# A change to a kernel

A Trainium2 kernel in Tile for eight cores. Each change is traced through the code before it is run; then its result is given, and at the end why.

## The inputs

From the reference program:

~~~python
kernel_name = 'mk_macaron_d1_jaxref_r8_b7d470'
_drawn_inputs = setup_float32
def setup_float32(seed: int=0):
    np.random.seed(seed)
    _w = jnp.asarray
    def _L0_attn_setup():
        import jax, jax.numpy as jnp
        import numpy as np
        B, T, C = (4, 512, 128)
        H = 16
        D = C // H
        W_SCALE = 0.02
        key = jax.random.key(0)
        ks = jax.random.split(key, 9)
        inp = {'x': jax.random.normal(ks[0], (B, T, C), dtype=jnp.float32)}
        for i, nm in enumerate(['q', 'k', 'v', 'o']):
            inp[f'W{nm}'] = jax.random.normal(ks[1 + i], (C, C), dtype=jnp.float32) * W_SCALE
            inp[f'b{nm}'] = jnp.zeros((C,), dtype=jnp.float32)
        return inp
    _L0_attn_in = _L0_attn_setup()
    def _L0_ffn_setup():
        import jax, jax.numpy as jnp
        import numpy as np
        E = 8
        K = 2
        CAP_FACTOR = 1.0
        key = jax.random.key(0)
        k0, k1, k2, k3 = jax.random.split(key, 4)
        B, S, M, H = (4, 256, 128, 512)
        x = jax.random.normal(k0, (B, S, M), jnp.float32)
        wg = jax.random.normal(k1, (M, E), jnp.float32) * 0.02
        w1 = jax.random.normal(k2, (E, M, H), jnp.float32) * 0.02
        b1 = jnp.zeros((E, H), jnp.float32)
        w2 = jax.random.normal(k3, (E, H, M), jnp.float32) * 0.02
        b2 = jnp.zeros((E, M), jnp.float32)
        return {'x': x, 'wg': wg, 'w1': w1, 'b1': b1, 'w2': w2, 'b2': b2}
    _L0_ffn_in = _L0_ffn_setup()
    _d = {'L0_attn_x': _L0_attn_in['x'], 'L0_attn_Wq': _L0_attn_in['Wq'], 'L0_attn_bq': _L0_attn_in['bq'], 'L0_attn_Wk': _L0_attn_in['Wk'], 'L0_attn_bk': _L0_attn_in['bk'], 'L0_attn_Wv': _L0_attn_in['Wv'], 'L0_attn_bv': _L0_attn_in['bv'], 'L0_attn_Wo': _L0_attn_in['Wo'], 'L0_attn_bo': _L0_attn_in['bo'], 'L0_ffn_wg': _L0_ffn_in['wg'], 'L0_ffn_w1': _L0_ffn_in['w1'], 'L0_ffn_b1': _L0_ffn_in['b1'], 'L0_ffn_w2': _L0_ffn_in['w2'], 'L0_ffn_b2': _L0_ffn_in['b2']}
    _x0 = _d['L0_attn_x']
    _d['L0_attn_x'] = jax.random.normal(jax.random.fold_in(jax.random.key(0), 1), (8, 512, 128), dtype=_x0.dtype)
    del _x0
    return _d
def setup_float32(seed=0):
    import zlib
    import numpy as np
    out = dict(_drawn_inputs(seed))
    spreads = {'L0_attn_bq': (0.0, 2.0),
     'L0_attn_bk': (0.0, 2.0),
     'L0_attn_bv': (0.0, 0.369),
     'L0_attn_bo': (0.0, 0.1),
     'L0_ffn_b1': (0.0, 0.381),
     'L0_ffn_b2': (0.0, 0.1)}
    factors = {'L0_attn_Wq': 37.826, 'L0_attn_Wk': 23.844, 'L0_attn_Wv': 8.0}
    for name, (base, spread) in spreads.items():
        noise = np.random.default_rng([zlib.crc32(name.encode()), seed]).standard_normal(out[name].shape)
        drawn = base * np.exp(spread * noise) if base else spread * noise
        out[name] = jnp.asarray(drawn.astype(out[name].dtype))
    for name, factor in factors.items():
        out[name] = (out[name] * factor).astype(out[name].dtype)
    return out
def setup_inputs():
    return {k: jnp.asarray(v).astype(jnp.bfloat16) for k, v in setup_float32(0).items()}
~~~

## The kernel

This version passes the check below.

~~~python
import ml_dtypes
import numpy as np
import concourse.bass as bass
from concourse import mybir
from concourse.kernels.custom_comms.mesh import tile_mesh_allgather_device
BF = mybir.dt.bfloat16
F32 = mybir.dt.float32
ALU = mybir.AluOpType
ACTF = mybir.ActivationFunctionType
AX = mybir.AxisListType
GROUPS = [list(range(8))]
CAP = 1024.0
def input_shard_spec():
    return {"L0_attn_x": (("core_a", "core_b", "hbm"), None, None)}
def bc(ap, axis, n):
    a = ap.unsqueeze(axis)
    shape = list(a.shape)
    shape[axis] = n
    return a.to_broadcast(shape)
def kernel(tc, ins, outs):
    nc = tc.nc
    x, out = ins["L0_attn_x"], outs[0]
    p = np.arange(128)
    ident = np.eye(128)
    lstr = (p[:, None] < p[None, :]).astype(np.float64)
    blk16 = ((p[:, None] // 8) == np.arange(16)[None, :]).astype(np.float64)
    bmask = ((p[:, None] // 8) == (p[None, :] // 8)).astype(np.float64)
    fold = np.eye(128)
    fold[127, :] = -1.0
    fold[:, 127] = 0.0
    ctab = nc.inline_tensor(
        np.concatenate([ident, fold, lstr, bmask, blk16], 1).astype(ml_dtypes.bfloat16), name="ctab"
    )
    lt = np.zeros((8, 8, 128), np.float32)
    for me in range(8):
        lt[me, :me, :] = 1.0
    ltab = nc.inline_tensor(lt.astype(ml_dtypes.bfloat16), name="ltab")
    with (
        tc.sbuf_pool(name="const", bufs=1) as cp,
        tc.sbuf_pool(name="work", bufs=1) as wp,
        tc.sbuf_pool(name="hp", bufs=6) as hp,
        tc.sbuf_pool(name="prp", bufs=4) as prp,
        tc.psum_pool(name="pu", bufs=4) as pu,
        tc.psum_pool(name="py", bufs=2) as py,
        tc.psum_pool(name="pm", bufs=2) as pm,
    ):
        x_bf = cp.tile([128, 4, 128], BF, name="x_bf")
        xr = x[:, :, :].rearrange("b (p j) c -> p (b j) c", p=128)
        ct = cp.tile([128, 528], BF, name="ct")
        wg = cp.tile([128, 8], BF, name="wg")
        w1r = cp.tile([128, 8, 512], BF, name="w1r")
        w1b = cp.tile([128, 8, 512], BF, name="w1b")
        w1 = cp.tile([128, 8, 512], BF, name="w1")
        w2 = cp.tile([128, 8, 4, 128], BF, name="w2")
        wraw = cp.tile([128, 4, 128], BF, name="wraw")
        w1v = ins["L0_ffn_w1"][:, :, :].rearrange("e c h -> c e h")
        w2v = ins["L0_ffn_w2"][:, :, :].rearrange("e (p k) c -> p e k c", k=4)
        nc.sync.dma_start(out=x_bf[:, 0:2, :], in_=xr[:, 0:2, :])
        nc.scalar.dma_start(out=x_bf[:, 2:4, :], in_=xr[:, 2:4, :])
        nc.sync.dma_start(out=ct[:], in_=ctab[:, :])
        nc.scalar.dma_start(out=wg[:], in_=ins["L0_ffn_wg"][:, :])
        nc.gpsimd.dma_start(out=w1[127:128, :, :], in_=ins["L0_ffn_b1"][:, :].unsqueeze(0))
        nc.scalar.preload_act_table_set("natural_log_exp_and_others")
        def load_w1b(e):
            src = ins["L0_ffn_w1"][e, 127, :].unsqueeze(0).to_broadcast([127, 512])
            nc.sync.dma_start(out=w1b[0:127, e, :], in_=src)
        def load_w1(a, b):
            nc.sync.dma_start(out=w1r[:, a:b, :], in_=w1v[:, a:b, :])
        load_w1(0, 1)
        load_w1(1, 2)
        idn, fld, lst, bm, b16 = ct[:, 0:128], ct[:, 128:256], ct[:, 256:384], ct[:, 384:512], ct[:, 512:528]
        pid = nc.gpsimd.partition_id()
        lme = cp.tile([128, 128], BF, name="lme")
        b2s = cp.tile([128, 128], BF, name="b2s")
        nc.vector.memset(lme[:], 0.0)
        nc.vector.memset(b2s[:], 0.0)
        nc.gpsimd.dma_start(out=lme[0:8, :], in_=ltab[bass.ds(pid, 1), :, :].rearrange("o r p -> (o r) p"))
        nc.gpsimd.dma_start(out=b2s[0:8, :], in_=ins["L0_ffn_b2"][:, :])
        load_w1(2, 3)
        load_w1b(2)
        load_w1(3, 4)
        nc.sync.dma_start(out=w2[:, 0:2, :, :], in_=w2v[:, 0:2, :, :])
        load_w1(4, 5)
        load_w1b(4)
        nc.sync.dma_start(out=w2[:, 2:3, :, :], in_=w2v[:, 2:3, :, :])
        bkv = cp.tile([128, 256], BF, name="bkv")
        bq2 = cp.tile([128, 128], BF, name="bq2")
        bo = cp.tile([128, 128], BF, name="bo")
        def bias_rows():
            for t in (bkv, bq2, bo):
                nc.gpsimd.memset(t[:], 0.0)
            nc.gpsimd.memset(bkv[0:2, 0:128], 1.0)
            nc.gpsimd.memset(bq2[0:2, :], 1.0)
            nc.sync.dma_start(out=bkv[0:1, 0:128], in_=ins["L0_attn_bk"][:].unsqueeze(0))
            nc.sync.dma_start(out=bkv[0:1, 128:256], in_=ins["L0_attn_bv"][:].unsqueeze(0))
            nc.sync.dma_start(out=bq2[0:1, :], in_=ins["L0_attn_bq"][:].unsqueeze(0))
            nc.sync.dma_start(out=bo[0:1, :], in_=ins["L0_attn_bo"][:].unsqueeze(0))
        def late_loads():
            nc.vector.memset(w1r[0:1, 5, 0:2], 0.0)
            load_w1(5, 6)
            load_w1b(5)
            nc.sync.dma_start(out=w2[:, 3:4, :, :], in_=w2v[:, 3:4, :, :])
            load_w1(6, 7)
            load_w1b(6)
            nc.sync.dma_start(out=w2[:, 4:5, :, :], in_=w2v[:, 4:5, :, :])
            load_w1(7, 8)
            load_w1b(7)
            nc.sync.dma_start(out=w2[:, 5:6, :, :], in_=w2v[:, 5:6, :, :])
            nc.sync.dma_start(out=w2[:, 6:8, :, :], in_=w2v[:, 6:8, :, :])
            for i, n in enumerate("qkvo"):
                nc.sync.dma_start(out=wraw[:, i, :], in_=ins["L0_attn_W" + n][:, :])
        junk = cp.tile([128, 512], BF, name="junk")
        nc.vector.memset(junk[:], 1.0)
        epsr = cp.tile([1, 8], BF, name="epsr")
        for e in range(8):
            nc.vector.memset(epsr[:, e : e + 1], -1e-7 * e)
        e127 = cp.tile([1, 128], BF, name="e127")
        nc.vector.memset(e127[:], 0.0)
        nc.vector.memset(e127[:, 127:128], 1.0)
        epst = cp.tile([128, 1], F32, name="epst")
        nc.vector.memset(epst[:], 1e-5)
        neg1 = cp.tile([128, 1], F32, name="neg1")
        nc.vector.memset(neg1[:], -1.0)
        H0, H1 = slice(0, 2), slice(2, 4)
        G3, Q2, Q3 = slice(0, 3), slice(2, 3), slice(3, 4)
        UNITS = [(js, e) for js in (H0, Q2, Q3) for e in range(8)]
        xnf = []
        for i in range(2):
            t = wp.tile([128, 4, 128], BF, name="xnf%d" % i)
            nc.vector.memset(t[:, :, 127:128], 1.0)
            xnf.append(t)
        class Norm:
            def __init__(self, xin, xn, tg, ncol):
                self.xin, self.xn, self.tg, self.ncol = xin, xn, tg, ncol
                self.st = wp.tile([128, 4, 6], F32, name="st" + tg)
                self.mv = wp.tile([128, 4, 2], F32, name="mv" + tg)
                self.lg = wp.tile([128, 4], F32, name="lg" + tg)
                self.rs = wp.tile([128, 4], F32, name="rs" + tg)
                self.xt = wp.tile([128, 4, 128], BF, name="xt" + tg)
            def moments(self, js, src=None):
                for j in range(js.start, js.stop):
                    nc.vector.bn_stats(self.st[:, j, :], self.xin[:, j, :] if src is None else src[:, j - js.start, :])
            def aggregate(self, js):
                for j in range(js.start, js.stop):
                    nc.vector.bn_aggr(self.mv[:, j, :], self.st[:, j, :])
            def scales(self, js):
                self.aggregate(js)
                self.log(js)
                self.power(js)
            def log(self, js):
                nc.scalar.activation(self.lg[:, js], self.mv[:, js, 1], ACTF.Ln, bias=epst[:])
            def power(self, js):
                nc.scalar.activation(self.rs[:, js], self.lg[:, js], ACTF.Exp, scale=-0.5)
            def stats(self, js, src=None):
                self.moments(js, src)
                self.scales(js)
            def normalise(self, js, src=None):
                for j in range(js.start, js.stop):
                    x_j = self.xin[:, j, 0 : self.ncol] if src is None else src[:, j - js.start, 0 : self.ncol]
                    nc.vector.tensor_scalar(
                        self.xn[:, j, 0 : self.ncol], x_j,
                        self.mv[:, j, 0:1], self.rs[:, j : j + 1], ALU.subtract, ALU.mult,
                    )
            def transpose(self, js, on_act=False):
                n = js.stop - js.start
                tp = pm.tile([128, n, 128], BF, name="tp", tag="m")
                for j in range(js.start, js.stop):
                    nc.tensor.transpose(tp[:, j - js.start, :], self.xn[:, j, :], idn)
                if on_act:
                    nc.scalar.activation(self.xt[:, js, :], tp[:], ACTF.Copy)
                else:
                    nc.vector.tensor_copy(self.xt[:, js, :], tp[:])
            def apply(self, js, on_act=False):
                self.normalise(js)
                self.transpose(js, on_act)
        class Ffn:
            def __init__(self, xin, nrm, tg, res, pooled):
                self.xin, self.xt, self.tg, self.res = xin, nrm.xt, tg, res
                self.w1k = w1[:].rearrange("c e (p k) -> c e k p", k=4)
                self.hs = {}
                self.pooled = pooled
                self.ys = {}
                self.mx = wp.tile([128, 4, 8], F32, name="mx" + tg)
                self.acc = wp.tile([128, 4, 128], F32, name="acc" + tg)
                self.lps = None
                self.every = wp.tile([128, 32], BF, name="every" + tg)
                self.Gb = wp.tile([128, 4, 128], BF, name="Gb" + tg)
                nc.gpsimd.memset(self.every[:], 0.0)
                nc.gpsimd.memset(self.Gb[:], 0.0)
            def logits(self, js, top=True):
                if self.lps is None:
                    self.lps = pm.tile([128, 4, 8], F32, name="lps" + self.tg, tag="m")
                for j in range(js.start, js.stop):
                    nc.tensor.matmul(self.lps[:, j, :], lhsT=self.xt[:, j, :], rhs=wgf[:, 0:8], start=True, stop=False)
                    nc.tensor.matmul(self.lps[:, j, :], lhsT=self.xt[:, j, :], rhs=wgf[:, 8:16], start=False, stop=True)
                if top:
                    self.top2(js)
            def top2(self, js):
                for j in range(js.start, js.stop):
                    nc.vector.max(self.mx[:, j, :], self.lps[:, j, :])
            def onehots(self):
                tg, mx = self.tg, self.mx
                M = wp.tile([128, 4, 2, 8], BF, name="M" + tg)
                self.M = M
                self.d = wp.tile([128, 4], F32, name="d" + tg)
                nc.vector.tensor_tensor(M[:], bc(self.lps[:], 2, 2), bc(mx[:, :, 0:2], 3, 8), ALU.is_equal)
                Mf = M[:].rearrange("p j k e -> p j (k e)")
                self.Mf = Mf
                nc.vector.tensor_tensor(self.d[:], mx[:, :, 1], mx[:, :, 0], ALU.subtract)
            def counts(self):
                tg, Mf = self.tg, self.Mf
                cps = pm.tile([128, 2, 16], F32, name="cps", tag="m")
                for i in range(2):
                    nc.tensor.matmul(cps[:], lhsT=junk[:, 0:128], rhs=Mf[:, 2 * i : 2 * i + 2, :], start=(i == 0), stop=(i == 1))
                cnt = wp.tile([1, 32], BF, name="cnt" + tg)
                nc.vector.tensor_copy(cnt[:], cps[0:1].rearrange("p i f -> p (i f)"))
                self.cnt = cnt
                every = self.every[0:8, :]
                with tc.collective(replica_groups=GROUPS, shared_outs=[every], sems=1) as cc:
                    (recv,) = cc.sems
                    inc = cc.remote_dma_broadcast_einops(
                        every, cnt[:], remote_sem=recv, repeat="R p f -> S (R p) f"
                    )
                    cc.wait_inc(recv, inc, acquire=[every])
            def ratio(self):
                tg, mx = self.tg, self.mx
                self.ex = wp.tile([128, 4], F32, name="ex" + tg)
                nc.scalar.activation(self.ex[:], self.d[:], ACTF.Exp)
            def weights(self):
                tg, d, ex = self.tg, self.d, self.ex
                g = wp.tile([128, 4, 2], F32, name="g" + tg)
                nc.vector.tensor_scalar(d[:], ex[:], 1.0, 2.0, ALU.add, ALU.mult)
                nc.vector.reciprocal(g[:, :, 0], d[:])
                nc.vector.tensor_tensor(g[:, :, 1], g[:, :, 0], ex[:], ALU.mult)
                self.MG = wp.tile([128, 4, 2, 8], F32, name="MG" + tg)
                nc.vector.tensor_tensor(self.MG[:], self.M[:], bc(g[:], 3, 8), ALU.mult)
            def positions(self):
                Mf = self.Mf
                self.pos = pm.tile([128, 4, 16], F32, name="pos", tag="m")
                for j in range(4):
                    nc.tensor.matmul(self.pos[:], lhsT=lst, rhs=bc(Mf[:, j, :], 1, 4), start=(j == 0), stop=False)
                for j in range(3):
                    nc.tensor.matmul(self.pos[:, j + 1 : 4, :], lhsT=idn, rhs=bc(Mf[:, j, :], 1, 3 - j), start=False, stop=False)
            def gates(self):
                tg, every, pos = self.tg, self.every, self.pos
                for i in range(2):
                    nc.tensor.matmul(pos[:], lhsT=lme[:], rhs=bc(every[:, 16 * i : 16 * i + 16], 1, 4), start=False, stop=False)
                    nc.tensor.matmul(
                        pos[:, :, 8:16], lhsT=junk[:, 0:128], rhs=bc(every[:, 16 * i : 16 * i + 8], 1, 4), start=False, stop=(i == 1)
                    )
                V = wp.tile([128, 4, 16], F32, name="V" + tg)
                nc.vector.scalar_tensor_tensor(
                    V[:], pos[:], CAP, self.MG[:].rearrange("p j k e -> p j (k e)"), ALU.is_lt, ALU.mult
                )
                self.G = wp.tile([128, 4, 8], F32, name="G" + tg)
                nc.vector.tensor_tensor(self.G[:], V[:, :, 0:8], V[:, :, 8:16], ALU.add)
                nc.vector.tensor_tensor(self.Gb[:, :, 0:8], V[:, :, 0:8], V[:, :, 8:16], ALU.add)
            def bias2a(self):
                gtp = pm.tile([128, 4, 128], F32, name="gtp", tag="m")
                for j in range(4):
                    nc.tensor.matmul(gtp[:, j, :], lhsT=self.Gb[:, j, :], rhs=idn, start=True, stop=True)
                self.gt = wp.tile([128, 4, 128], BF, name="gt" + self.tg)
                nc.scalar.activation(self.gt[:], gtp[:], ACTF.Copy)
            def bias2b(self):
                bps = pm.tile([128, 4, 128], F32, name="bps", tag="m")
                for j in range(4):
                    nc.tensor.matmul(bps[:, j, :], lhsT=self.gt[:, j, :], rhs=b2s[:], start=True, stop=True)
                nc.vector.tensor_tensor(self.acc[:, H0, :], bps[:, H0, :], self.acc[:, H0, :], ALU.add)
                nc.vector.tensor_tensor(self.acc[:, H1, :], bps[:, H1, :], self.xin[:, H1, :], ALU.add)
            def up(self, u, between=None):
                js, e = UNITS[u]
                n = js.stop - js.start
                h = hp.tile([128, 4, 128 * n], BF, name="h", tag="h")
                self.hs[u] = h
                rhs = self.xt[:, js, :].rearrange("c j t -> c (j t)")
                kk = 4 // n
                for a in range(n):
                    ps = pu.tile([128, kk, 128 * n], F32, name="ups", tag="u")
                    for k in range(kk):
                        nc.tensor.matmul(ps[:, k, :], lhsT=self.w1k[:, e, kk * a + k, :], rhs=rhs, start=True, stop=True)
                    nc.scalar.activation(h[:, kk * a : kk * a + kk, :], ps[:], ACTF.Relu)
                    if a == 0 and between is not None:
                        between()
            def down(self, u):
                js, e = UNITS[u]
                n = js.stop - js.start
                y = py.tile([128, n, 128], F32, name="y", tag="y")
                self.ys[u] = y
                for j in range(n):
                    for k in range(4):
                        nc.tensor.matmul(
                            y[:, j, :], lhsT=self.hs[u][:, k, 128 * j : 128 * j + 128], rhs=w2[:, e, k, :],
                            start=(k == 0), stop=(k == 3),
                        )
            def combine(self, u):
                js, e = UNITS[u]
                n = js.stop - js.start
                y = self.ys[u]
                if u not in self.pooled:
                    for i in range(n):
                        j = js.start + i
                        nc.vector.scalar_tensor_tensor(
                            (self.res if e == 7 else self.acc)[:, j, :], y[:, i, :], self.G[:, j, e : e + 1],
                            (self.xin if u == 0 else self.acc)[:, j, :], ALU.mult, ALU.add,
                        )
                else:
                    pr = prp.tile([128, n, 128], F32, name="pr", tag="pr")
                    nc.vector.tensor_tensor(pr[:], y[:], bc(self.G[:, js, e], 2, 128), ALU.mult)
                    nc.gpsimd.tensor_tensor(self.acc[:, js, :], self.acc[:, js, :], pr[:], ALU.add)
            def run(self, n0, nd, hook):
                done = 0
                def lower(upto):
                    nonlocal done
                    while done < 24 and done <= upto:
                        if done >= nd:
                            self.down(done)
                        if done == 2:
                            self.bias2b()
                        self.combine(done)
                        hook("down", done)
                        if done == 0:
                            self.bias2a()
                        done += 1
                self.gates()
                for u in range(n0, 24):
                    self.up(u)
                    hook("up", u)
                    lower(min(u - 2 if u < 9 or u > 21 else u - 3, done + 1))
                hook("last", 23)
                lower(23)
        ENG = {mybir.EngineType.SP, mybir.EngineType.PE, mybir.EngineType.Activation, mybir.EngineType.DVE}
        with tc.manual_schedule(engines=ENG):
            def keep_warm(n):
                warm = py.tile([128, 512], F32, name="warm", tag="y")
                for i in range(n):
                    nc.tensor.matmul(warm[:], lhsT=junk[:, 0:128], rhs=junk[:], start=True, stop=True)
            def tick_over(n):
                warm = py.tile([128, 512], F32, name="warm", tag="y")
                for i in range(n):
                    nc.tensor.matmul(warm[:, 0:128], lhsT=junk[:, 0:128], rhs=junk[:, 0:128], start=True, stop=True)
            keep_warm(6)
            n1 = Norm(x_bf, xnf[0], "1", 127)
            n1.stats(H0)
            n1.stats(H1)
            wgp = pu.tile([128, 8], F32, name="wgp", tag="u")
            nc.tensor.matmul(wgp[:], lhsT=e127[:], rhs=epsr[:], start=True, stop=False)
            nc.tensor.matmul(wgp[:], lhsT=fld, rhs=wg[:], start=False, stop=True)
            wgf = cp.tile([128, 16], BF, name="wgf")
            x1 = wp.tile([128, 4, 128], F32, name="x1")
            f1 = Ffn(x_bf, n1, "1", x1, (2, 3, 4, 5))
            def fold_w1(e, on_act, pool=pu, tag="u"):
                wps = pool.tile([128, 512], F32, name="wps", tag=tag)
                nc.tensor.matmul(wps[:], lhsT=fld, rhs=w1r[:, e, :], start=True, stop=True)
                if on_act:
                    nc.scalar.activation(w1[0:127, e, :], wps[0:127, :], ACTF.Copy)
                else:
                    nc.vector.tensor_copy(w1[0:127, e, :], wps[0:127, :])
            def sub_w1(e, eng):
                eng.tensor_tensor(w1[0:127, e, :], w1r[0:127, e, :], w1b[0:127, e, :], ALU.subtract)
            n1.normalise(H0)
            nc.vector.tensor_copy(wgf[:, 0:8], wgp[:])
            n1.normalise(H1)
            nc.vector.tensor_tensor(wgf[:, 8:16], wgp[:], wgf[:, 0:8], ALU.subtract)
            fold_w1(0, True)
            n1.transpose(H0)
            n1.transpose(H1)
            fold_w1(1, False)
            sub_w1(2, nc.gpsimd)
            f1.logits(H0, False)
            f1.up(0)
            f1.logits(H1, False)
            f1.top2(slice(0, 4))
            f1.onehots()
            late_loads()
            f1.up(1, f1.ratio)
            f1.counts()
            bias_rows()
            fold_w1(3, False, py, "y")
            sub_w1(4, nc.gpsimd)
            f1.weights()
            f1.positions()
            f1.up(2)
            f1.down(0)
            f1.down(1)
            xn2 = wp.tile([128, 4, 128], BF, name="xn2")
            n2 = Norm(x1, xn2, "2", 128)
            xt2 = n2.xt
            fq = wp.tile([128, 512], BF, name="fq")
            eq = wp.tile([128, 512], F32, name="eq")
            rq = wp.tile([128, 512], F32, name="rq")
            fk = wp.tile([128, 4, 128], BF, name="fk")
            ek = wp.tile([128, 4, 128], F32, name="ek")
            rk = wp.tile([128, 4, 128], F32, name="rk")
            vv = wp.tile([128, 4, 144], BF, name="vv")
            nc.gpsimd.memset(vv[:, :, 128:144], 1.0)
            wt = cp.tile([128, 4, 128], BF, name="wt")
            def prep_attn():
                wps = pm.tile([128, 4, 128], BF, name="wtp", tag="m")
                for i in range(4):
                    nc.tensor.transpose(wps[:, i, :], wraw[:, i, :], idn)
                nc.vector.tensor_copy(wt[:], wps[:])
            kq = {}
            def project(js):
                n = js.stop - js.start
                alone = n == 1
                if alone:
                    both = pu.tile([128, 2, 128], F32, name="kq", tag="u")
                    kp, qp = both[:, 0:1, :], both[:, 1:2, :]
                    vp = py.tile([128, 1, 128], F32, name="v", tag="y")[:]
                else:
                    kp, vp, qp = (pu.tile([128, n, 128], F32, name="kvq", tag="u")[:] for i in range(3))
                qf = qp.rearrange("c j t -> c (j t)")
                kq[js.start] = kp, vp, qf
                def bias(w, y):
                    for i in range(n):
                        nc.tensor.matmul(
                            y[:, i, :], lhsT=junk[:, 0:128], rhs=bkv[:, 128 * w - 128 : 128 * w], start=(i == 0), stop=False
                        )
                def rows(w, y, last=True):
                    for i in range(n):
                        nc.tensor.matmul(
                            y[:, i, :], lhsT=xt2[:, js.start + i, :], rhs=wt[:, w, :], start=False, stop=last and i == n - 1
                        )
                def bias_q():
                    nc.tensor.matmul(qf, lhsT=bq2[:], rhs=junk[:, 0 : 128 * n], start=not alone, stop=False)
                def rows_q():
                    nc.tensor.matmul(
                        qf, lhsT=wt[:, 0, :], rhs=xt2[:, js, :].rearrange("c j t -> c (j t)"), start=False, stop=True
                    )
                if alone:
                    bias(1, kp)
                    bias_q()
                    bias(2, vp)
                    yield
                    rows(1, kp, False)
                    rows_q()
                    rows(2, vp)
                else:
                    bias(1, kp)
                    rows(1, kp)
                    bias_q()
                    rows_q()
                    yield
                    bias(2, vp)
                    rows(2, vp)
                yield
            def phi_k1(js):
                kp, vp, qp = kq[js.start]
                nc.vector.tensor_scalar(rk[:, js, :], kp, 1.0, None, ALU.min)
            def phi_ke(js):
                nc.scalar.activation(ek[:, js, :], rk[:, js, :], ACTF.Exp, bias=neg1[:])
            def phi_k2(js):
                nc.vector.tensor_tensor(fk[:, js, :], ek[:, js, :], kq[js.start][0], ALU.max)
            def copy_v(js):
                nc.scalar.activation(vv[:, js, 0:128], kq[js.start][1], ACTF.Copy)
            def phi_q1(js):
                ts = slice(128 * js.start, 128 * js.stop)
                nc.vector.tensor_scalar(rq[:, ts], kq[js.start][2], 1.0, None, ALU.min)
            def phi_qe(js):
                ts = slice(128 * js.start, 128 * js.stop)
                nc.scalar.activation(eq[:, ts], rq[:, ts], ACTF.Exp, bias=neg1[:])
            def phi_q2(js):
                ts = slice(128 * js.start, 128 * js.stop)
                nc.vector.tensor_tensor(fq[:, ts], eq[:, ts], kq[js.start][2], ALU.max)
            spun = {}
            def spin(n):
                if "t" not in spun:
                    spun["t"] = pm.tile([128, 512], F32, name="spun", tag="m")
                for i in range(n):
                    nc.tensor.matmul(spun["t"][:, 0:128], lhsT=junk[:, 0:128], rhs=junk[:, 0:128], start=True, stop=True)
            x1h = wp.tile([128, 4, 128], BF, name="x1h")
            x1l = wp.tile([128, 4, 128], BF, name="x1l")
            def split(js):
                nc.gpsimd.tensor_copy(x1h[:, js, :], x1[:, js, :])
                nc.gpsimd.tensor_tensor(x1l[:, js, :], x1[:, js, :], x1h[:, js, :], ALU.subtract)
            T0, T1 = slice(0, 1), slice(1, 2)
            steps = {
                4: [prep_attn],
                7: [lambda: n2.moments(T0), lambda: split(H0)],
                8: [lambda: n2.moments(T1)],
                9: [lambda: n2.aggregate(H0), lambda: n2.log(H0)],
                10: [lambda: n2.power(H0)],
                11: [lambda: n2.normalise(T0)],
                12: [lambda: n2.normalise(T1)],
                13: [lambda: n2.transpose(H0)],
                15: [lambda: n2.moments(Q2), lambda: split(Q2)],
                16: [lambda: n2.aggregate(Q2), lambda: n2.log(Q2)],
                17: [lambda: n2.power(Q2)],
                18: [lambda: n2.normalise(Q2)],
                20: [lambda: n2.transpose(Q2)],
            }
            def hook1(what, u):
                if what == "up" and 3 <= u <= 5:
                    sub_w1(u + 2, nc.vector)
                if what == "down":
                    for step in steps.get(u, ()):
                        step()
            aps = {}
            def out_bias(js):
                aps[js.start] = py.tile([128, 2, 128], F32, name="aps", tag="y")
                y = aps[js.start][:]
                nc.tensor.matmul(y, lhsT=idn, rhs=x1h[:, js, :], start=True, stop=False)
                nc.tensor.matmul(y, lhsT=idn, rhs=x1l[:, js, :], start=False, stop=False)
                for i in range(2):
                    nc.tensor.matmul(y[:, i, :], lhsT=junk[:, 0:128], rhs=bo[:], start=False, stop=False)
            f1.run(3, 2, hook1)
            n2.moments(Q3)
            n2.scales(Q3)
            proj = project(G3)
            next(proj)
            phi_k1(G3)
            phi_ke(G3)
            next(proj)
            proj = project(Q3)
            next(proj)
            n2.normalise(Q3)
            n2.transpose(Q3, True)
            spin(6)
            split(Q3)
            phi_q1(G3)
            phi_qe(G3)
            phi_k2(G3)
            next(proj)
            out_bias(H0)
            copy_v(G3)
            phi_k1(Q3)
            phi_ke(Q3)
            phi_q1(Q3)
            copy_v(Q3)
            phi_k2(Q3)
            phi_qe(Q3)
            phi_q2(G3)
            spin(7)
            kv = pm.tile([128, 144], F32, name="kv", tag="m")
            for j in range(4):
                nc.tensor.matmul(kv[:], lhsT=fk[:, j, :], rhs=vv[:, j, :], start=(j == 0), stop=(j == 3))
            kvm = wp.tile([128, 144], BF, name="kvm")
            nc.vector.tensor_tensor(kvm[:], kv[:], ct[:, 384:528], ALU.mult)
            phi_q2(Q3)
            out_bias(H1)
            o = wp.tile([128, 4, 128], BF, name="o")
            den = wp.tile([128, 4, 16], F32, name="den")
            rden = wp.tile([128, 4, 16], F32, name="rden")
            lden = wp.tile([128, 4, 16], F32, name="lden")
            ot = wp.tile([128, 4, 128], BF, name="ot")
            x2 = wp.tile([128, 4, 128], F32, name="x2")
            n3 = Norm(x2, xnf[1], "3", 127)
            x3 = wp.tile([128, 4, 128], BF, name="x3")
            f2 = Ffn(x2, n3, "3", x3, ())
            nps = {}
            def numden(js):
                nps[js.start] = pu.tile([128, 2, 144], F32, name="nps", tag="u")
                for i in range(2):
                    j = js.start + i
                    nc.tensor.matmul(
                        nps[js.start][:, i, :], lhsT=fq[:, 128 * j : 128 * j + 128], rhs=kvm[:],
                        start=True, stop=True,
                    )
            def clamp(js):
                nc.vector.tensor_scalar(den[:, js, :], nps[js.start][:, :, 128:144], 1e-6, None, ALU.max)
            def invert(js):
                nc.vector.reciprocal(rden[:, js, :], den[:, js, :])
            def invert_by_log(js):
                nc.scalar.activation(lden[:, js, :], den[:, js, :], ACTF.Ln)
                nc.scalar.activation(rden[:, js, :], lden[:, js, :], ACTF.Exp, scale=-1.0)
            def divide(js):
                np_ = nps[js.start]
                nc.vector.tensor_tensor(
                    o[:, js, :].rearrange("p j (h e) -> p j h e", h=16),
                    np_[:, :, 0:128].rearrange("p j (h e) -> p j h e", h=16),
                    bc(rden[:, js, :], 3, 8),
                    ALU.mult,
                )
            def turn(js):
                otp = pm.tile([128, 2, 128], BF, name="otp", tag="m")
                for i in range(2):
                    nc.tensor.transpose(otp[:, i, :], o[:, js.start + i, :], idn)
                nc.scalar.activation(ot[:, js, :], otp[:], ACTF.Copy)
            def out_proj(js):
                for i in range(2):
                    nc.tensor.matmul(
                        aps[js.start][:, i, :], lhsT=ot[:, js.start + i, :], rhs=wt[:, 3, :], start=False, stop=(i == 1)
                    )
            def keep_x2(js):
                nc.vector.tensor_copy(x2[:, js, :], aps[js.start][:])
            numden(H0)
            numden(H1)
            clamp(H0)
            clamp(H1)
            invert(H0)
            invert_by_log(H1)
            divide(H0)
            spin(14)
            turn(H0)
            divide(H1)
            spin(4)
            turn(H1)
            spin(4)
            out_proj(H0)
            n3.stats(H0, aps[0])
            out_proj(H1)
            n3.stats(H1, aps[2])
            n3.normalise(H0, aps[0])
            spin(20)
            n3.transpose(H0, True)
            n3.normalise(H1, aps[2])
            n3.transpose(H1)
            f2.logits(H0, False)
            f2.up(0)
            f2.logits(H1, False)
            keep_x2(H0)
            f2.top2(slice(0, 4))
            f2.onehots()
            f2.up(1, f2.ratio)
            f2.counts()
            keep_x2(H1)
            f2.up(2)
            f2.weights()
            f2.positions()
            f2.down(0)
            f2.down(1)
            spun.clear()
            ov = out[:, :, :].rearrange("r (p j) c -> p r j c", p=128)
            def send(js):
                n = js.stop - js.start
                got = cp.tile([128, 8, 128 * n], BF, name="got%d" % js.start)
                tile_mesh_allgather_device(
                    tc, got[:], x3[:, js, :].rearrange("p j c -> p (j c)"), "R p f -> S p R f", replica_groups=GROUPS
                )
                nc.sync.dma_start(out=ov[:, :, js, :], in_=got[:].rearrange("p r (j c) -> p r j c", j=n))
            def hook2(what, u):
                if what == "down" and u == 7:
                    send(H0)
                if what == "down" and u == 15:
                    send(Q2)
            f2.run(3, 2, hook2)
            send(Q3)
~~~

## The check

Each version is built for the chip and then run in the instruction-level simulator with its race detector on. The run must end, and the outputs must be finite and agree with the reference within bounds. A version can fail by a data race, a semaphore race, a deadlock, NaN or inf, wrong values, a read of memory that it has not written, or a refusal by the build. The simulator fills memory that was never written with NaN and refuses most reads of bytes that still belong to an earlier tile. Tile gives a tile its slot at its first write; tiles of one tag take their slots in the order in which the code first writes them, while other ready work may be reordered; a deadlock over slots is found when the kernel is built.

## Change 1, to the kernel above

~~~diff
--- before.py
+++ after.py
@@ -45,7 +45,6 @@
         tc.psum_pool(name="pm", bufs=2) as pm,
     ):
         x_bf = cp.tile([128, 4, 128], BF, name="x_bf")
-        xr = x[:, :, :].rearrange("b (p j) c -> p (b j) c", p=128)
         ct = cp.tile([128, 528], BF, name="ct")
         wg = cp.tile([128, 8], BF, name="wg")
         w1r = cp.tile([128, 8, 512], BF, name="w1r")
@@ -55,8 +54,8 @@
         wraw = cp.tile([128, 4, 128], BF, name="wraw")
         w1v = ins["L0_ffn_w1"][:, :, :].rearrange("e c h -> c e h")
         w2v = ins["L0_ffn_w2"][:, :, :].rearrange("e (p k) c -> p e k c", k=4)
-        nc.sync.dma_start(out=x_bf[:, 0:2, :], in_=xr[:, 0:2, :])
-        nc.scalar.dma_start(out=x_bf[:, 2:4, :], in_=xr[:, 2:4, :])
+        nc.sync.dma_start(out=x_bf[:, 0:2, :], in_=x[:, 0:256, :].rearrange("b (p j) c -> p (b j) c", p=128))
+        nc.scalar.dma_start(out=x_bf[:, 2:4, :], in_=x[:, 256:512, :].rearrange("b (j p) c -> p (b j) c", p=128))
         nc.sync.dma_start(out=ct[:], in_=ctab[:, :])
         nc.scalar.dma_start(out=wg[:], in_=ins["L0_ffn_wg"][:, :])
         nc.gpsimd.dma_start(out=w1[127:128, :, :], in_=ins["L0_ffn_b1"][:, :].unsqueeze(0))
@@ -237,10 +236,13 @@
             def positions(self):
                 Mf = self.Mf
                 self.pos = pm.tile([128, 4, 16], F32, name="pos", tag="m")
-                for j in range(4):
-                    nc.tensor.matmul(self.pos[:], lhsT=lst, rhs=bc(Mf[:, j, :], 1, 4), start=(j == 0), stop=False)
-                for j in range(3):
-                    nc.tensor.matmul(self.pos[:, j + 1 : 4, :], lhsT=idn, rhs=bc(Mf[:, j, :], 1, 3 - j), start=False, stop=False)
+                every = junk[:, 0:128]
+                terms = [(lst, j, 0, 2) for j in range(2)] + [(idn, 0, 1, 2)]
+                terms += [(every, j, 2, 4) for j in range(2)] + [(lst, 2, 2, 3), (every, 2, 3, 4), (lst, 3, 3, 4)]
+                for i, (table, j, a, b) in enumerate(terms):
+                    nc.tensor.matmul(
+                        self.pos[:, a:b, :], lhsT=table, rhs=bc(Mf[:, j, :], 1, b - a), start=(i == 0), stop=False
+                    )
             def gates(self):
                 tg, every, pos = self.tg, self.every, self.pos
                 for i in range(2):
@@ -620,14 +622,28 @@
             f2.down(0)
             f2.down(1)
             spun.clear()
-            ov = out[:, :, :].rearrange("r (p j) c -> p r j c", p=128)
             def send(js):
-                n = js.stop - js.start
-                got = cp.tile([128, 8, 128 * n], BF, name="got%d" % js.start)
-                tile_mesh_allgather_device(
-                    tc, got[:], x3[:, js, :].rearrange("p j c -> p (j c)"), "R p f -> S p R f", replica_groups=GROUPS
-                )
-                nc.sync.dma_start(out=ov[:, :, js, :], in_=got[:].rearrange("p r (j c) -> p r j c", j=n))
+                if js == H0:
+                    got = cp.tile([128, 8, 256], BF, name="got0")
+                    tile_mesh_allgather_device(
+                        tc, got[:], x3[:, js, :].rearrange("p j c -> p (j c)"), "R p f -> S p R f", replica_groups=GROUPS
+                    )
+                    nc.sync.dma_start(
+                        out=out[:, 0:256, :].rearrange("r (p j) c -> p r (j c)", p=128), in_=got[:]
+                    )
+                else:
+                    got = cp.tile([64, 8, 256], BF, name="got%d" % js.start)
+                    with tc.collective(replica_groups=GROUPS, shared_outs=[got[:]], sems=1) as cc:
+                        (recv,) = cc.sems
+                        inc = cc.remote_dma_broadcast_einops(
+                            got[:], x3[:, js.start, :], remote_sem=recv,
+                            repeat="R (q k) c -> S q R (k c)", sizes={"q": 64, "k": 2},
+                        )
+                        cc.wait_inc(recv, inc, acquire=[got[:]])
+                    t = 128 * js.start
+                    nc.sync.dma_start(
+                        out=out[:, t : t + 128, :].rearrange("r (q k) c -> q r (k c)", k=2), in_=got[:]
+                    )
             def hook2(what, u):
                 if what == "down" and u == 7:
                     send(H0)
~~~

### Trace

1. The diff in order.
   - Load: `xr` goes. `x_bf[:, 0:2, :]` now comes from x rows 0:256 as `(p j)`, and `x_bf[:, 2:4, :]` from rows 256:512 as `(j p)`.
   - `positions`: seven matmuls become eight on `self.pos` (pm, tag "m", one bank) with tables `lst`, `idn` and `junk[:, 0:128]`, on column ranges a:b. Only the first has `start`.
   - `send`: `ov` goes. H0 keeps the helper with a new output view. Q2 and Q3 get `got` tiles [64, 8, 256], a direct collective with one semaphore, and a new view of `out`.

2. Load shapes. x is sharded over eight cores, so b=1 and a core holds [1, 512, 128]. In the first half j=2, so partition p, slot j holds token 2p+j: p=0 has 0 and 1, p=64 has 128 and 129, p=127 has 254 and 255. In the second half slot 2+j' holds token 256+128j'+p: slot 2 covers 256..383 and slot 3 covers 384..511. Both sources are [128, 2, 128], matching their destinations, and their last dimension is contiguous. `(b j)` merges a size-one b, so its stride never counts. All 512 tokens are loaded once.

3. Does anything else still assume token 4p+j? Norms, up, down, combine and the biases work row by row. The attention forms `kv` with `lhsT=fk[:, j, :]` summed over all j and all partitions; no causal mask appears, so a permutation of tokens leaves it unchanged. `counts` sums over all tokens. Only `positions` and `send` depend on order, and both are edited.

4. Does `positions` count each earlier token exactly once? `lst[p', p]` is 1 for p' < p, and a matmul computes lhsT.T @ rhs.
   - Column 0 (token 2p): earlier tokens are both slots of lower partitions. Terms `(lst, 0, 0, 2)` and `(lst, 1, 0, 2)` give that.
   - Column 1 (token 2p+1): the same two terms plus slot 0 of its own partition, from `(idn, 0, 1, 2)`.
   - Column 2: all 256 tokens of slots 0 and 1 from `(every, 0, 2, 4)` and `(every, 1, 2, 4)`, plus lower partitions of slot 2 from `(lst, 2, 2, 3)`.
   - Column 3: the same 256, all 128 of slot 2 from `(every, 2, 3, 4)`, plus `(lst, 3, 3, 4)`.
   
   For p=127 in column 3 the predecessors number 256+128+127 = 511, the right count for local token 511. The later `lme` term adds lower ranks and the `junk` term adds all first choices to columns 8:16; neither depends on local order.

5. Names and values there. `every` is a local alias of `junk[:, 0:128]`, filled by `nc.vector.memset(junk[:], 1.0)` long before; `gates` assigns its own `every` from `self.every`, so neither disturbs the other. `bc(Mf[:, j, :], 1, b - a)` is [128, b-a, 16], against outputs of 2, 1, 2 or 1 columns: equal in every term. Operands are BF in SBUF and the output is F32 in PSUM, legal for TensorE.

6. Accumulation bits: the first matmul with `start` covers only `self.pos[:, 0:2, :]`. Does the fourth, the first to touch 2:4, add to stale data? The Trainium skill, page PSUM, says a starting matmul clears the bits over the whole 2 KiB bank in the quadrants it writes, and a later matmul without it overwrites where the bit is clear. The tile is 256 bytes per partition in its own padded bank, and M=128 covers all four quadrants. So term `(every, 0, 2, 4)` overwrites columns 2:4, `(every, 1, 2, 4)` adds, and the rest add. No second `start` occurs before `gates` reads. MATMULs run in program order on TensorE, so the clear precedes them. That suspicion closes at the `start=(i == 0)` line.

7. `send(H0)`: `js == H0` compares slices by value; `slice(2, 3)` and `slice(3, 4)` are unequal. `got` is [128, 8, 256], and the view of `out[:, 0:256, :]` is "p r (j c)" with j=2: row 2p+j at (j c) offset 128j, the layout loaded in step 2. `(j c)` merges because j steps 128 elements.

8. `send(Q2)`: the source `x3[:, 2, :]` is [128, 128], with partition p holding token 256+p. The pattern `R (q k) c -> S q R (k c)` puts p=2q+k in partition q, rank R, offset 128k: p=0 to (0, 0), p=65 to (32, 128), p=127 to (63, 128). Element count per sender is 128·128 = 64·256. The store uses t = 256 and row 2q+k at (k c), so q=63, k=1 lands in row 383. For Q3, t = 384 and the last row is 511. All rows are written once, with no overlap with H0's 0:256.

9. Does the fold mis-address? The Trainium skill's DMA page warns that an SBUF side whose non-leading dim steps whole partitions takes the wrong bytes. On the destination k moves 128 elements inside partition q, which is legal. On the source, (q k) in that order is a single partition walk of 128 steps of one row followed by c; it can be expressed with partitions in dim 0 alone, and its element order q, k, c matches the destination's. Whether the einops helper keeps the source merged is not printed; the printed pattern does not force a split.

10. Synchronisation of the direct collective. `with tc.collective(..., shared_outs=[got[:]], sems=1)` has the form of `counts`: `inc` comes from the broadcast and `cc.wait_inc(recv, inc, acquire=[got[:]])` precedes the store on `nc.sync`. Eight senders each fill their own R block, so all 64×8×256 elements are written before the read. The source `x3[:, 2, :]` is written by combines 8..15 with `self.res if e == 7`, so at u=15; the hook follows that combine. For Q3, u=23 is done before `send(Q3)`. Each `got` has its own name and no reuse, so no late remote write hits a reused slot.

11. Space: got2 and got3 grow from 2 KiB to 4 KiB per partition, 4 KiB more in all. Weights are about 42 KiB, h tiles 12 KiB and the work tiles a few tens, far under 208 KiB. PSUM tags are unchanged.

12. Weighing. Token order is consistent across load, count and store; bits and waits close. The riskiest new access is the partition-folding remote broadcast, closed by `cc.wait_inc(recv, inc, acquire=[got[:]])` for order and by the matching q, k, c element order for addresses; its lowering is the residual doubt. The forecast is a pass.

Verdict before the run: it passes the check (chance of passing: 80 in 100).

### Result

The version passed the check.

## Why change 1 passed

A near version read memory that it had not written, or went out of bounds:

~~~text
concourse.bass_interp.WorkerFailure: Worker process crashed during simulation: 1 (exit code 1), 3 (exit code 1), 4 (exit code 1), 8 (exit code 1)
Worker 1 raised ValueError: got2_1296: access pattern [[16384, 8], [1, 16384]] at element offset 0, with 2-byte elements, spans bytes [0, 32768) of each partition, counted from the tensor's first byte there, but the tensor's bytes there are [0, 2048). On trn2 a run past the end does not wrap into the next partition: it lands on whatever is allocated after the tensor in the same one. Keep the access inside the tensor, or allocate one tensor that covers the whole range
(The other workers' errors are in this exception's `raised`, and on stderr.)
~~~

From that version to this one:

~~~diff
--- before.py
+++ after.py
@@ -633,16 +633,15 @@
                     )
                 else:
-                    got = cp.tile([128, 1024], BF, name="got%d" % js.start)
+                    got = cp.tile([64, 8, 256], BF, name="got%d" % js.start)
                     with tc.collective(replica_groups=GROUPS, shared_outs=[got[:]], sems=1) as cc:
                         (recv,) = cc.sems
                         inc = cc.remote_dma_broadcast_einops(
                             got[:], x3[:, js.start, :], remote_sem=recv,
-                            repeat="R (q k) c -> S (R q) (k c)", sizes={"q": 16, "k": 8},
+                            repeat="R (q k) c -> S q R (k c)", sizes={"q": 64, "k": 2},
                         )
                         cc.wait_inc(recv, inc, acquire=[got[:]])
                     t = 128 * js.start
                     nc.sync.dma_start(
-                        out=out[:, t : t + 128, :].rearrange("r (q k) c -> r q (k c)", k=8),
-                        in_=got[:].rearrange("(r q) f -> r q f", r=8),
+                        out=out[:, t : t + 128, :].rearrange("r (q k) c -> q r (k c)", k=2), in_=got[:]
                     )
             def hook2(what, u):
~~~

The riskiest spot is the store and receive buffer of Q2 and Q3. Each `got` must hold its data so that, in its one store, every partition step sits in dim 0. `got = cp.tile([64, 8, 256], BF, ...)` does that: partition q, then rank R, then 256 contiguous elements, matched by `"R (q k) c -> S q R (k c)"`, and the store reads plain `in_=got[:]` against `"r (q k) c -> q r (k c)"`.

The near version put the rank into the partitions: `[128, 1024]`, filled by `"S (R q) (k c)"` and viewed as `(r q) f -> r q f` with r=8. There dim 0 steps 16 rows of 1024 elements, which is the printed `[16384, 8]`, and q and f merge to `[1, 16384]`: 32768 bytes along one partition of a tile holding 2048. The simulator's message gives the rule, and the Trainium skill's DMA page says the same: later dims stay inside the partition.

Order holds through `acquire=[got[:]]`: the store, a later read of `got`, waits for the announced count, though the `wait_inc` line itself executes nothing. In `positions`, token order matches the new load, and the single `start` clears the bank's bits in all four quadrants.

The trace in hindsight. The forecast was right. Steps 2, 4, 8 and 9 decided it: load, count and store share one token order, and the folded operands keep partitions in dim 0. Recounted: 511 predecessors for slot 3 at p=127; Q3 ends at row 511; 4 KiB more for the two `got` tiles. One figure is false, in step 11: `w1r`, `w1b`, `w1` and `w2` take 8 KiB per partition each and `wraw` and `wt` 1 KiB each, so the weights are 34 KiB, not about 42; the conclusion that space suffices stands. Step 9 left the helper's handling of the source open, and step 12 carried that as residual doubt; the run settles it for the simulator, while the chip is not run.

To carry over. When a change folds partitions into a row around a plain `dma_start`, write out each SBUF side's step and count pairs: dim 0 alone may move across partitions, and the later dims must fit in one partition's bytes.
